# A change to a kernel

A Trainium2 kernel in Tile. Each change is traced through the code before it is run; then its result is given, and at the end why.

## The inputs

From the reference program:

~~~python
kernel_name = 'mk_decoder_postln_d2_seqx_r4_93d3ae'
~~~

The reference program's inputs, by name, type and shape:

~~~text
x: float32 [4, 512, 256]
ctx_1024: float32 [4, 512, 256]
mask_BxSxS2_bk1: bool [4, 512, 512]
L0_attn_fwd_in_proj_w: float32 [1024, 256]
L0_attn_fwd_conv_w: float32 [512, 4]
L0_attn_fwd_conv_b: float32 [512]
L0_attn_fwd_x_proj_w: float32 [48, 512]
L0_attn_fwd_dt_proj_w: float32 [512, 16]
L0_attn_fwd_dt_proj_b: float32 [512]
L0_attn_fwd_A_log: float32 [512, 16]
L0_attn_fwd_D: float32 [512]
L0_attn_fwd_out_proj_w: float32 [256, 512]
L0_attn_bwd_in_proj_w: float32 [1024, 256]
L0_attn_bwd_conv_w: float32 [512, 4]
L0_attn_bwd_conv_b: float32 [512]
L0_attn_bwd_x_proj_w: float32 [48, 512]
L0_attn_bwd_dt_proj_w: float32 [512, 16]
L0_attn_bwd_dt_proj_b: float32 [512]
L0_attn_bwd_A_log: float32 [512, 16]
L0_attn_bwd_D: float32 [512]
L0_attn_bwd_out_proj_w: float32 [256, 512]
L0_attn_ln_gamma: float32 [256]
L0_attn_ln_beta: float32 [256]
L0_xattn_w_q: float32 [16, 256, 64]
L0_xattn_w_k: float32 [16, 256, 64]
L0_xattn_w_v: float32 [16, 256, 64]
L0_xattn_w_o: float32 [1024, 256]
L0_xattn_b_o: float32 [256]
L0_xattn_gamma: float32 [256]
L0_xattn_beta: float32 [256]
L0_ffn_shared_up: float32 [1, 256, 1024]
L0_ffn_shared_down: float32 [1, 1024, 256]
L0_ffn_routed_up: float32 [8, 256, 1024]
L0_ffn_routed_down: float32 [8, 1024, 256]
L0_ffn_router_w: float32 [256, 8]
L1_attn_Wq: float32 [256, 256]
L1_attn_bq: float32 [256]
L1_attn_Wk: float32 [256, 256]
L1_attn_bk: float32 [256]
L1_attn_Wv: float32 [256, 256]
L1_attn_bv: float32 [256]
L1_attn_Wo: float32 [256, 256]
L1_attn_bo: float32 [256]
L1_attn_Wq_lsr: float32 [16, 16, 32]
L1_attn_Wk_lsr: float32 [16, 16, 32]
L1_xattn_W_Q: float32 [16, 256, 16]
L1_xattn_W_K: float32 [16, 256, 16]
L1_xattn_W_V: float32 [16, 256, 16]
L1_xattn_g_w: float32 [256, 256]
L1_xattn_g_b: float32 [256]
L1_xattn_out_w: float32 [256, 256]
L1_xattn_out_b: float32 [256]
L1_ffn_t_emb: float32 [4, 256]
L1_ffn_sw1: float32 [256, 512]
L1_ffn_sb1: float32 [512]
L1_ffn_sw3: float32 [256, 512]
L1_ffn_sb3: float32 [512]
L1_ffn_sw2: float32 [512, 256]
L1_ffn_sb2: float32 [256]
L1_ffn_w1: float32 [8, 256, 256]
L1_ffn_b1: float32 [8, 256]
L1_ffn_w2: float32 [8, 256, 256]
L1_ffn_b2: float32 [8, 256]
~~~

## The kernel

This version passes the check below. Parts that the changes do not touch are left out, as marked.

~~~python
from contextlib import ExitStack
import numpy as np
import concourse.bass as bass
import concourse.tile as tile
from concourse import mybir
from concourse._compat import with_exitstack
F32 = mybir.dt.float32
R32 = mybir.dt.float32r
U8 = mybir.dt.uint8
BF = mybir.dt.bfloat16
U32 = mybir.dt.uint32
I32 = mybir.dt.int32
# ... lines 13 to 15 left out
PSUM = bass.MemoryType.PSUM
B, S, D = 4, 512, 256
NT = B * S
P = 128
TB = S // P
DI, NST, DTR = 512, 16, 16
NH = 16
NTB = NT // P
NE = 8
NTILE = 2 * NTB + NE - 1
BIG = -1.0e30
EPS = 1e-5
class K:
    pass
# ... lines 30 to 37 left out
def load_row(nc, pool, ap, n, name):
    t = pool.tile([P, n], F32, name=name)
    nc.scalar.dma_start(out=t, in_=ap.partition_broadcast(P))
    return t
def load_w(nc, pool, ap, name, tag=None):
    kdim, n = ap.shape
    t = pool.tile([P, kdim // P, n], F32, name=name, tag=tag or name)
    nc.sync.dma_start(out=t, in_=ap.rearrange("(c p) n -> p c n", p=P))
    return t
def rstd_of(nc, pool, var, n, power, eps, name, k):
    v = pool.tile([P, n], F32, name=name + "_v")
    nc.gpsimd.tensor_scalar(v, var, eps, None, ALU.add)
    r = pool.tile([P, n], F32, name=name + "_r")
    nc.gpsimd.tensor_tensor(r, v, power[:, 0:n], ALU.pow)
    return r
def layernorm4(nc, k, y, out, name):
    mv = k.small.tile([P, TB, 2], F32, name="ln_mv")
    for i in range(TB):
        st = k.small.tile([P, 6], F32, name="ln_st")
        nc.vector.bn_stats(st, y[:, i, :])
        nc.vector.bn_aggr(mv[:, i, :], st)
# ... lines 59 to 66 stand in the diff
            nc.tensor.transpose(ps[:, i * P : (i + 1) * P], x[:, i, c * P : (c + 1) * P], k.ident)
        if c % 2:
            nc.scalar.copy(xT[:, c, :], ps)
        else:
            nc.vector.tensor_copy(xT[:, c, :], ps)
    return xT
def mamba_weights(nc, tc, k, pool, a):
    k.mw = []
    for d in ("fwd", "bwd"):
        w = K()
        w.xp = load_w(nc, pool, a[d + "_x_projT"], d + "_xp")
        w.dtb = load_col(nc, pool, a[d + "_dt_b"], 4, d + "_dtb")
        w.Dc = load_col(nc, pool, a[d + "_D"], 4, d + "_Dc")
        w.cw = pool.tile([P, 4, 4], F32, name=d + "_cw")
        nc.sync.dma_start(out=w.cw, in_=a[d + "_conv_w"].rearrange("(c p) n -> p c n", p=P))
        w.cb = load_col(nc, pool, a[d + "_conv_b"], 4, d + "_cb")
        nc.vector.tensor_scalar(w.cw, w.cw, 0.5, None, ALU.mult)
        nc.vector.tensor_scalar(w.cb, w.cb, 0.5, None, ALU.mult)
        w.A = pool.tile([P, 4, NST], F32, name=d + "_A")
        nc.sync.dma_start(out=w.A, in_=a[d + "_A_log"].rearrange("(c p) n -> p c n", p=P))
        nc.scalar.activation(w.A, w.A, AF.Exp)
        nc.vector.tensor_scalar(w.A, w.A, -1.0, None, ALU.mult)
        k.mw.append(w)
def mamba_pre(nc, tc, k, a, b, di, m, big, med, ps, dram):
    w = k.mw[di]
    inp = a[("fwd", "bwd")[di] + "_in_projT"]
    m.wx = med.tile([P, 2, DI], F32, name="m_wx")
    nc.sync.dma_start(out=m.wx, in_=inp[:, 0:DI].rearrange("(c p) n -> p c n", p=P))
    m.xT = med.tile([P, 2, S], F32, name="m_xT", bufs=2)
    src = a["xT"] if di == 0 else a["xTr"]
# ... lines 97 to 104 stand in the diff
        for kk in range(2):
            nc.tensor.matmul(pp, lhsT=m.wx[:, kk, c * P : (c + 1) * P], rhs=m.xT[:, kk, :], start=kk == 0, stop=kk == 1)
        xa = med.tile([P, S], F32, name="m_xa", bufs=2)
        nc.scalar.activation(xa, pp, AF.Identity, scale=w.cw[:, c, 3:4], bias=w.cb[:, c : c + 1])
        for s in range(1, 4):
            nc.vector.scalar_tensor_tensor(xa[:, s:], pp[:, : S - s], w.cw[:, c, 3 - s : 4 - s], xa[:, s:], ALU.mult, ALU.add)
        th = med.tile([P, S], F32, name="m_th", bufs=2)
# ... lines 112 to 117 stand in the diff
    dlb = med.tile([48, S], F32, name="m_dlb", tag="m_th", bufs=2)
    nc.scalar.copy(dlb, pd)
    m.bd = dram.tile([NST, S], F32, name="m_bd")
    nc.sync.dma_start(out=m.bd, in_=dlb[16:32, :])
    yield
    pt = ps.tile([P, TB, NST], F32, name="m_pt", tag="mpp", bufs=1)
    for i in range(TB):
        nc.tensor.transpose(pt[:, i, :], dlb[32:48, i * P : (i + 1) * P], k.ident[32:48, 32:48])
    m.C = med.tile([P, TB, NST], F32, name="m_C", bufs=2)
    nc.scalar.copy(m.C, pt)
    m.dt = big.tile([P, 4, S], F32, name="m_dt", bufs=2)
    w1 = big.tile([P, 4, S], F32, name="m_w1", tag="m_dtx", bufs=2)
    for c in range(4):
        pq = ps.tile([P, S], F32, name="m_pq", tag="mpp", bufs=1)
        nc.tensor.matmul(pq, lhsT=dtp[:, c * P : (c + 1) * P], rhs=dlb[0:16, :], start=True, stop=True)
        nc.scalar.activation(m.dt[:, c, :], pq, AF.Relu, bias=w.dtb[:, c : c + 1])
# ... lines 134 to 136 left out
        nc.scalar.activation(w1[:, c, :], u, AF.Identity, bias=1.0)
        nc.vector.scalar_tensor_tensor(u, w1[:, c, :], 1.0, u, ALU.subtract, ALU.subtract)
        nc.gpsimd.tensor_tensor(m.dt[:, c, :], m.dt[:, c, :], u, ALU.subtract)
        yield
    nc.scalar.activation(w1, w1, AF.Ln)
    nc.vector.tensor_tensor(m.dt, m.dt, w1, ALU.add)
# ... lines 143 to 145 left out
def mamba_scan(nc, tc, k, a, di, m, big, med, ps):
    w = k.mw[di]
    acc = big.tile([P, TB, DI], F32, name="m_acc")
# ... lines 149 to 155 left out
    for n in range(NST + 1):
        if n < NST:
            Bb = med.tile([P, S], F32, name="m_Bb", bufs=2)
            nc.sync.dma_start(out=Bb, in_=m.bd[n, :].partition_broadcast(P))
            h = big.tile([P, 4, S], F32, name="m_h", bufs=2)
        for c in range(4):
# ... lines 162 to 168 left out
            if n > 0:
                ht = ps.tile([P, DI], F32, name="m_ht", tag="mht", bufs=2)
                for cc in range(4):
                    nc.tensor.transpose(ht[:, cc * P : (cc + 1) * P], hp[:, cc, c * P : (c + 1) * P], k.ident)
                late.append((n - 1, c, ht))
            if len(late) > 1 or n == NST and c == 3:
                add(*late.pop(0))
# ... lines 176 to 180 left out
def mamba_out(nc, tc, k, a, di, m, med, ps):
    w = k.mw[di]
    for c in range(4):
        yt = ps.tile([P, S], F32, name="m_yt", tag="mht", bufs=2)
        for i in range(TB):
            nc.tensor.transpose(yt[:, i * P : (i + 1) * P], m.acc[:, i, c * P : (c + 1) * P], k.ident)
        nc.vector.scalar_tensor_tensor(m.xc[:, c, :], m.xc[:, c, :], w.Dc[:, c : c + 1], yt, ALU.mult, ALU.add)
    yield
    wo = med.tile([P, 4, D], F32, name="m_wo", tag="m_wx")
    nc.sync.dma_start(out=wo, in_=a[("fwd", "bwd")[di] + "_out_projT"].rearrange("(c p) n -> p c n", p=P))
    for c in range(4):
        pz = ps.tile([P, S], F32, name="m_pz", tag="mpp", bufs=1)
        for kk in range(2):
            nc.tensor.matmul(pz, lhsT=m.wz[:, kk, c * P : (c + 1) * P], rhs=m.xT[:, kk, :], start=kk == 0, stop=kk == 1)
# ... lines 195 to 200 left out
    yo = med.tile([P, TB, D], F32, name=f"m_yo{di}")
# ... lines 202 to 222 left out
def softmax_rows(nc, k, sp, n, bias, scale, smp, small, name, z, bufs=3):
    sm = smp.tile([P, 512], F32, name=name + "_sm", bufs=bufs)
    mx = small.tile([P, 1], F32, name=name + "_mx")
# ... lines 226 to 232 left out
def xattn_keys(nc, k, a, kv, wp, med, ps):
    wk, wv = load_w(nc, wp, a["x_wk"], "x_wk"), load_w(nc, wp, a["x_wv"], "x_wv")
    for b in range(B):
        ctxT = med.tile([P, 2, S], F32, name="x_ctxT")
        nc.sync.dma_start(out=ctxT, in_=a["ctxT"][:, b, :].rearrange("(c p) t -> p c t", p=P))
        for c in range(8):
            pk = ps.tile([P, S], F32, name="x_pk", tag="kv")
# ... lines 240 to 246 left out
            for n, t in enumerate((hi, lo)):
                nc.sync.dma_start(out=kv.k[n, b, c], in_=t.bitcast(F32))
        for i in range(TB):
            v = med.tile([P, 2, S], F32, name="x_vw")
            for c in range(2):
                pv = ps.tile([P, S], F32, name="x_pv", tag="kv")
# ... lines 253 to 256 left out
            nc.sync.dma_start(out=kv.v[b, i], in_=v.rearrange("p c n -> p (c n)"))
def xattn(nc, tc, k, a, b, kv, xin, big, med, ps, xout):
    xT = to_T(nc, k, xin, "x_xT", med, ps, "xps", psum_bufs={"bufs": 2})
# ... lines 260 to 263 left out
    cnt = k.small.tile([P, TB], F32, name="x_cnt")
# ... lines 265 to 269 left out
    nc.sync.dma_start(out=cb, in_=a["ctx"][b].rearrange("(i p) d -> p i d", p=P))
# ... lines 271 to 277 left out
    def values(hg):
        v = big.tile([P, TB, D], F32, name="x_v", bufs=2)
        nc.sync.dma_start(out=v, in_=kv.v[b, :, :, hg * D : (hg + 1) * D].rearrange("i p n -> p i n"))
        return v
    def queries(pair, dst):
        h2 = pair % 2
        pq = ps.tile([P, S], F32, name="x_pq", tag="xps", bufs=2)
        for kk in range(2):
            nc.tensor.matmul(pq, lhsT=wt["x_wq"][:, kk, h2 * P : (h2 + 1) * P], rhs=xT[:, kk, :], start=kk == 0, stop=kk == 1)
# ... lines 287 to 292 left out
        for e in range(2):
# ... lines 294 to 297 left out
            st.append(t)
        dst["q"] = st
        yield
    def keys(pair):
        st = []
        for e in range(2):
            t = med.tile([P, S], R32, name="x_sk", bufs=4)
            for half in range(2):
                nc.sync.dma_start(out=t.bitcast(F32)[64 * half : 64 * half + 64, :], in_=kv.k[0, b, pair, 64 * e : 64 * e + 64, :])
            st.append(t)
        lo = med.tile([P, S], R32, name="x_kl", bufs=2)
        nc.sync.dma_start(out=lo.bitcast(F32), in_=kv.k[1, b, pair])
        return st, lo
    def prepare(pair, dst):
        if pair % 2 == 0:
            load("x_wq", pair // 2)
            dst["v"] = values(pair // 2)
        dst["k"], dst["kl"] = keys(pair)
        yield from queries(pair, dst)
    def settle(pair, z, pa, oT):
# ... lines 318 to 323 stand in the diff
        for i in range(TB):
            nc.tensor.transpose(pz[:, i * P : (i + 1) * P], zr[:, i, :, :].rearrange("p h d -> p (h d)"), k.ident)
        zT = med.tile([P, S], F32, name="x_zT", tag="x_zr")
        nc.scalar.copy(zT, pz)
        yield
        nc.vector.tensor_tensor(oT[:, h2, :], pa, zT, ALU.mult)
        if h2:
            wo = wt["x_wo"]
            yield
            yield
            for j in range(2):
                po = ps.tile([P, 2, D], F32, name="x_po", tag="xtp", bufs=2)
                for i in range(2):
                    t0 = (2 * j + i) * P
                    for hh in range(2):
                        nc.tensor.matmul(po[:, i, :], lhsT=oT[:, hh, t0 : t0 + P], rhs=wo[:, hh, :], start=hh == 0, stop=hh == 1)
                nc.vector.tensor_tensor(cb[:, 2 * j : 2 * j + 2, :], po, cb[:, 2 * j : 2 * j + 2, :], ALU.add)
                yield
    cur, pend = {}, iter(())
    for _ in prepare(0, cur):
        yield
    for pair in range(8):
        nxt = {}
        pre = prepare(pair + 1, nxt) if pair < 7 else iter(())
# ... lines 348 to 354 left out
        z = k.small.tile([P, TB, 2], F32, name="x_z")
        ex, pts = {}, {}
        def score(i, e):
# ... lines 358 to 362 left out
            ex[i, e] = softmax_rows(nc, k, sp, S, mb[:, i, :], 0.125, med, k.small, "x", z[:, i, e : e + 1])
# ... lines 364 to 374 left out
        for i in range(TB + 2):
# ... lines 376 to 382 left out
            next(pend, None)
            if i in (1, 2):
                next(pre, None)
# ... lines 386 to 390 left out
    for _ in pend:
        pass
    mv = k.small.tile([P, TB, 2], F32, name="ln_mv")
    for i in range(TB):
        st = k.small.tile([P, 6], F32, name="ln_st")
        nc.vector.bn_stats(st, cb[:, i, :])
        nc.vector.bn_aggr(mv[:, i, :], st)
    sd = k.small.tile([P, TB], F32, name="x_sd")
    nc.gpsimd.tensor_scalar(sd, mv[:, :, 1], float(D) / (D - 1), None, ALU.mult)
    s2 = k.small.tile([P, TB], F32, name="x_s2")
# ... lines 401 to 410 left out
def route(nc, k, lg, keep, pool, ps):
    mx = keep.tile([P, NTB, NE], F32, name="rt_mx")
    m1 = pool.tile([P, NTB], F32, name="rt_m1")
    nc.vector.tensor_reduce(m1, lg, AX.X, ALU.max)
    pr = pool.tile([P, NTB, NE], F32, name="rt_pr")
    nc.vector.tensor_tensor(pr, lg, bc(m1, NE, 2), ALU.subtract)
# ... lines 417 to 419 left out
    nc.vector.tensor_tensor(pr, pr, bc(m1, NE, 2), ALU.mult)
    ix = pool.tile([P, NTB, NE], U32, name="rt_ix")
# ... lines 422 to 426 left out
    oh = pool.tile([P, 2, NE, NTB], F32, name="rt_oh")
    io = k.iota8[:, 0:NE].unsqueeze(2).to_broadcast([P, NE, NTB])
    for s in range(2):
        nc.vector.tensor_tensor(oh[:, s, :, :], io, bc(ixf[:, :, s], NE, 1), ALU.is_equal)
    sel = pool.tile([P, NE * NTB], F32, name="rt_sel")
# ... lines 432 to 435 left out
    tot = pool.tile([P, 2, NE * NTB], F32, name="rt_tot")
    nc.vector.tensor_copy(tot, pp)
    cum = pool.tile([P, NE * NTB], F32, name="rt_cum")
    nc.vector.tensor_tensor_scan(cum, k.seg, tot[:, 1, :], 0.0, ALU.mult, ALU.add)
    cnt = cum.rearrange("p (e t) -> p e t", t=NTB)[:, :, NTB - 1]
    g1 = pool.tile([P, NE, NTB], F32, name="rt_g1")
    nc.vector.tensor_tensor(g1, bc(cnt, NTB, 2), bc(k.iota128, NE, 1), ALU.is_gt)
    nt = pool.tile([P, NE], F32, name="rt_nt")
    nc.vector.tensor_reduce(nt, g1, AX.X, ALU.add)
    end = pool.tile([P, NE], F32, name="rt_end")
    nc.vector.tensor_tensor_scan(end, k.ones[:, 0:NE], nt, 0.0, ALU.mult, ALU.add)
    st = pool.tile([P, NE], F32, name="rt_st")
    nc.vector.tensor_tensor(st, end, nt, ALU.subtract)
    nc.vector.tensor_scalar(st, st, float(P), None, ALU.mult)
    nc.vector.tensor_tensor(cum, cum, tot[:, 1, :], ALU.subtract)
    nc.vector.tensor_tensor(cum, cum, tot[:, 0, :], ALU.add)
    c3 = cum.rearrange("p (e t) -> p e t", t=NTB)
    nc.vector.tensor_tensor(c3, c3, bc(st, NTB, 2), ALU.add)
    slot = keep.tile([P, 2, NTB], U32, name="rt_slot")
    sf = pool.tile([P, 2, NTB], F32, name="rt_sf")
    for s in range(2):
        nc.vector.tensor_tensor(oh[:, s, :, :], oh[:, s, :, :], c3, ALU.mult)
        nc.vector.tensor_reduce(sf[:, s, :], oh[:, s, :, :].rearrange("p e t -> p t e"), AX.X, ALU.add)
    nc.vector.tensor_copy(slot, sf)
    te = pool.tile([P, NTILE, NE], F32, name="rt_te")
    nc.vector.tensor_tensor(te, bc(end, NTILE, 1), bc(k.iota8[:, 0:NTILE], NE, 2), ALU.is_le)
    ef = pool.tile([P, NTILE], F32, name="rt_ef")
    nc.vector.tensor_reduce(ef, te, AX.X, ALU.add)
    nc.vector.tensor_scalar(ef, ef, float(NE - 1), None, ALU.min)
# ... lines 465 to 495 stand in the diff
                nc.tensor.matmul(pg[:, i, :], lhsT=xT[:, kk, i * P : (i + 1) * P], rhs=wr[:, kk, :], start=kk == 0, stop=kk == 1)
        nc.vector.tensor_copy(lg[:, b * TB : (b + 1) * TB, :], pg)
        xTs.append(xT)
    def shared_up(j):
        xT, i = xTs[j // TB], j % TB
        h = med.tile([P, 8, P], F32, name="f_h", tag="f_hT", bufs=2)
        for f in range(0, 8, 4):
            pu = ps.tile([P, 4, P], F32, name="f_pu", tag="fup", bufs=2)
            for ff in range(4):
                for kk in range(2):
                    nc.tensor.matmul(pu[:, ff, :], lhsT=sup[:, kk, (f + ff) * P : (f + ff + 1) * P], rhs=xT[:, kk, i * P : (i + 1) * P], start=kk == 0, stop=kk == 1)
            nc.scalar.activation(h[:, f : f + 4, :], pu, AF.Gelu)
        return h
    def shared_down(j, h):
# ... lines 510 to 516 stand in the diff
    sc = []
    for j in range(NTB):
        for s in range(2):
            g = nc.gpsimd.indirect_dma_start(out=xrt, out_offset=bass.IndirectOffsetOnAxis(ap=m.slot[:, s, j : j + 1], axis=0), in_=xs[j // TB][:, j % TB, :], in_offset=None)
            for o in sc:
                tc.declare_no_dep(g.ins, o, reason="slots are distinct")
            sc.append(g.ins)
    h = shared_up(0)
    for j in range(NTB):
# ... lines 526 to 536 stand in the diff
            nc.tensor.transpose(pt[:, c, :], xt[:, c * P : (c + 1) * P], k.ident)
        xT = med.tile([P, 2, P], F32, name="f_xtT", bufs=2)
# ... lines 539 to 545 stand in the diff
                nc.tensor.matmul(pu, lhsT=xT[:, kk, :], rhs=wu[:, bass.ds(er, 1), kk, f * S : (f + 1) * S], start=kk == 0, stop=kk == 1)
            nc.scalar.activation(h[:, f, :], pu, AF.Gelu)
        return h
    def turn(h):
        hT = med.tile([P, 8, P], F32, name="f_hT", bufs=2)
        for f in range(2):
            ph = ps.tile([P, TB, P], F32, name="f_ph", tag="fht", bufs=2)
            for c in range(4):
                nc.tensor.transpose(ph[:, c, :], h[:, f, c * P : (c + 1) * P], k.ident)
            if f:
                nc.scalar.copy(hT[:, 4 * f : 4 * f + 4, :], ph)
            else:
                nc.vector.tensor_copy(hT[:, 4 * f : 4 * f + 4, :], ph)
        return hT
    def reduce(j, er, hT):
# ... lines 561 to 567 stand in the diff
    er, h = nx[0], expand(*nx)
    nx = fetch(1)
    for j in range(NTILE):
        hT = turn(h)
        e0 = er
        if j + 1 < NTILE:
            er, h = nx[0], expand(*nx)
        if j + 2 < NTILE:
            nx = fetch(j + 2)
        reduce(j, e0, hT)
        yield
def ffn_gather(nc, k, m, accd, yrt, xs, pool):
    for b in range(B):
        nc.sync.dma_start(out=xs[b], in_=accd[b * S : (b + 1) * S, :].rearrange("(i p) d -> p i d", p=P))
        for i in range(TB):
            for s in range(2):
                j = b * TB + i
                g = pool.tile([P, D], F32, name="f_g", bufs=4)
                nc.gpsimd.indirect_dma_start(out=g, out_offset=None, in_=yrt, in_offset=bass.IndirectOffsetOnAxis(ap=m.slot[:, s, j : j + 1], axis=0))
                nc.vector.scalar_tensor_tensor(xs[b][:, i, :], g, m.gate[:, j, s : s + 1], xs[b][:, i, :], ALU.mult, ALU.add)
            yield
        layernorm4(nc, k, xs[b], xs[b], "f_ln")
        yield
def setw(nc, k, pool, a, mats, cols, rows):
    for n in mats:
        setattr(k, n, load_w(nc, pool, a[n], n))
    for n, c in cols:
        setattr(k, n, load_col(nc, pool, a[n], c, n))
    for n in rows:
        setattr(k, n, load_row(nc, pool, a[n], D, n))
def set_consts(nc, k, pool, a, names):
    for n, m in names:
        t = pool.tile([P, m], F32, name="c_" + n)
        nc.sync.dma_start(out=t, in_=a["c_" + n])
        setattr(k, n, t)
def make_vpad(nc, pool, name, n):
    out = []
    for i in range(n):
        t = pool.tile([P, TB, 8, 2, 32], F32, name=f"{name}{i}")
        nc.gpsimd.memset(t, 0.0)
# ... lines 608 to 623 stand in the diff
        t = pool.tile([P, TB, D], F32, name="r_" + n)
        nc.sync.dma_start(out=t, in_=a["c_" + n].rearrange("(i p) d -> p i d", p=P))
        setattr(k, n, t)
    set_consts(nc, k, pool, a, (("tri", P), ("bdm", P), ("eo", 2)))
def glu_weights(nc, k, pool, a):
    setw(nc, k, pool, a, ("g_s1", "g_s3", "g_s2"), (("g_b1s", 4), ("g_b3s", 4)), ("g_b2s",))
    nc.vector.tensor_scalar(k.g_s2, k.g_s2, 0.5, None, ALU.mult)
    k.g_b1h = pool.tile([P, 4], F32, name="g_b1h")
    nc.vector.tensor_scalar(k.g_b1h, k.g_b1s, 0.5, None, ALU.mult)
    k.w1 = pool.tile([P, 8, 2, D], F32, name="g_w1")
    nc.sync.dma_start(out=k.w1, in_=a["g_w1"].rearrange("e (c p) n -> p e c n", p=P))
    k.w2 = pool.tile([P, 8, 2, D], F32, name="g_w2")
    nc.sync.dma_start(out=k.w2, in_=a["g_w2"].rearrange("e (c p) n -> p e c n", p=P))
    nc.vector.tensor_scalar(k.w2, k.w2, 0.25, None, ALU.mult)
    k.gb1 = pool.tile([P, 8, 2], F32, name="g_gb1")
    nc.sync.dma_start(out=k.gb1, in_=a["g_b1"].rearrange("e (c p) -> p e c", p=P))
    k.bias2 = pool.tile([P, 8, D], F32, name="g_bias2")
def glu_bias(nc, k, pool, a):
    b2 = pool.tile([P, 8, D], F32, name="g_b2", bufs=1)
    nc.scalar.dma_start(out=b2, in_=a["g_b2"].partition_broadcast(P))
# ... lines 644 to 649 left out
def fill_vpad(nc, vp, i, src, bias):
    sv = src.rearrange("p (g e d) -> p g e d", g=8, e=2)
    for e in range(2):
        dst = vp[:, i, :, e, e * 16 : e * 16 + 16]
        if bias is None:
# ... lines 655 to 658 left out
def l1_project(nc, tc, k, x, m, med, ps, dram):
    m.xT = to_T(nc, k, x, "a_xT", med, ps, "pre", bufs=1)
# ... lines 661 to 663 left out
    for wt, bt, nm in ((k.a_wq, k.a_bq, "q"), (k.a_wk, k.a_bk, "k")):
        qT = med.tile([P, 2, S], F32, name="a_T" + nm, bufs=1)
        qTs.append(qT)
        for c in range(2):
            pq = ps.tile([P, S], F32, name="a_pq", tag="pre")
            for kk in range(2):
                nc.tensor.matmul(pq, lhsT=wt[:, kk, c * P : (c + 1) * P], rhs=m.xT[:, kk, :], start=kk == 0, stop=kk == 1)
            nc.scalar.activation(qT[:, c, :], pq, AF.Identity, bias=bt[:, c : c + 1])
            yield
        m.d.append(dram.tile([2, NH, 32, S], F32, name="a_d" + nm))
    for c in range(4):
        for side in range(2):
            pq = ps.tile([P, S], F32, name="a_pq", tag="pre")
            nc.tensor.matmul(pq, lhsT=k.lsr[side][:, c, :], rhs=qTs[side][:, c // 2, :], start=True, stop=True)
# ... lines 678 to 681 left out
            for n, t in enumerate((hi, lo)):
                nc.sync.dma_start(out=m.d[side][n, 4 * c : 4 * c + 4, :, :].rearrange("r p t -> (r p) t"), in_=t.bitcast(F32))
            yield
def l1_stacks(nc, m, c4, big):
    st = []
    for side, parts in enumerate(((0, 1, 0), (0, 0, 1))):
        t = big.tile([96, 4, S], R32, name="a_s" + "qk"[side], bufs=3)
        for n, part in enumerate(parts):
            nc.sync.dma_start(out=t.bitcast(F32)[32 * n : 32 * n + 32, :, :], in_=m.d[side][part, 4 * c4 : 4 * c4 + 4, :, :].rearrange("r p t -> p r t"))
        st.append(t)
    return st
def l1_values(nc, k, m, ps):
    for j in range(2):
        pv = ps.tile([P, 2, D], F32, name="a_pv", tag="pre")
        for i in range(2):
            t0 = (2 * j + i) * P
            for kk in range(2):
                nc.tensor.matmul(pv[:, i, :], lhsT=m.xT[:, kk, t0 : t0 + P], rhs=k.a_wv[:, kk, :], start=kk == 0, stop=kk == 1)
            fill_vpad(nc, m.v, 2 * j + i, pv[:, i, :], k.a_bv)
        yield
def l1_out(nc, k, m, x, ps):
    nc.gpsimd.tensor_tensor(x, x, bc(k.a_bo, TB, 1), ALU.add)
    yield
    for j in range(2):
        two = slice(2 * j, 2 * j + 2)
        po = ps.tile([P, 2, D], F32, name="a_po", tag="pre")
        for i in range(2):
            t0 = (2 * j + i) * P
            for c in range(2):
                nc.tensor.matmul(po[:, i, :], lhsT=m.oT[:, c, t0 : t0 + P], rhs=k.a_wo[:, c, :], start=c == 0, stop=c == 1)
# ... lines 712 to 715 left out
def l1_heads(nc, tc, k, ms, st, big, med, ps, LAG=2):
    cells = [(b, c4, r, i) for b in range(B) for c4 in range(4) for r in range(4) for i in range(TB)]
    ex, pts = {}, {}
    def score(b, c4, r, i):
        m = ms[b]
        if c4 == r == i == 0:
            m.z = k.small.tile([P, TB, NH], F32, name="a_z", bufs=2)
# ... lines 723 to 728 left out
        ex[b, c4, r, i] = softmax_rows(nc, k, sp[:, 0:n], n, k.cmask[:, S - n : S], 1.0 / np.sqrt(32.0).item(), med, k.small, "a", m.z[:, i, h : h + 1], bufs=6)
    def turn(b, c4, r, i):
# ... lines 731 to 733 left out
        e = ex.pop((b, c4, r, i))
# ... lines 735 to 746 left out
    def settle(m, c8):
        zs = k.small.tile([P, TB, 8], F32, name="a_zs", bufs=2)
# ... lines 749 to 814 left out
def ret_query(nc, tc, k, x, m, big, med, ps):
    xT = to_T(nc, k, x, "r_xT", med, ps, "rp", bufs=1)
# ... lines 817 to 819 left out
    for ip in range(2):
        rotate(nc, k, med, ret_proj(nc, ps, xT, k.r_wq, ip), k.cosq, k.sinq, ip, qx)
        yield
        pg = ret_proj(nc, ps, xT, k.r_gw, ip)
# ... lines 824 to 836 left out
def ret_norm(nc, k, x, m, ret, ip, med, ps):
# ... lines 838 to 842 left out
    mu = k.small.tile([P, 2 * NH], F32, name="r_mu", bufs=2)
# ... lines 844 to 850 left out
    va = k.small.tile([P, 2 * NH], F32, name="r_va", bufs=2)
    nc.vector.tensor_reduce(va, g(sq), AX.X, ALU.add)
    nc.gpsimd.tensor_scalar(va, va, 4.0 / 16, 4.0 * EPS, ALU.mult, ALU.add)
    rs = k.small.tile([P, 2 * NH], F32, name="r_rs", bufs=2)
# ... lines 855 to 872 left out
def ret_mix(nc, tc, k, x, m, big, med, ps):
# ... lines 874 to 877 left out
    for t in range(len(cells) + 1):
# ... lines 879 to 889 left out
        if t > 0:
            ip, c, g = cells[t - 1]
            if g == 0:
                pr = ps.tile([P, 2 * P], F32, name="r_pr", tag="pr")
                for n, i in enumerate(i for i in (2 * ip, 2 * ip + 1) if i > 0):
# ... lines 895 to 899 left out
            if g == 3:
# ... lines 901 to 903 left out
                if c == 1:
                    norms.append(ret_norm(nc, k, x, m, ret, ip, med, ps))
        for n in norms:
            next(n, None)
    for n in norms:
        for _ in n:
# ... lines 910 to 912 left out
def l1_ffn(nc, tc, k, b2, xTb, big, med, ps, out):
# ... lines 914 to 930 left out
    for r in range(8):
        xr = [xTb[:, kk, r::8] for kk in range(2)]
        hr = []
        for e in ((3 * r) % 8, (3 * r + 7) % 8):
            pe = ps.tile([P, 2, P], F32, name="g_pe", tag="aps")
            hh = med.tile([P, 2, P], F32, name="g_hh", bufs=4)
            for f in range(2):
                for kk in range(2):
                    nc.tensor.matmul(pe[:, f, :], lhsT=k.w1[:, e, kk, f * P : (f + 1) * P], rhs=xr[kk], start=kk == 0, stop=kk == 1)
                nc.scalar.activation(hh[:, f, :], pe[:, f, :], AF.Gelu, bias=k.gb1[:, e, f : f + 1])
            hr.append((e, hh))
        py = ps.tile([P, D], F32, name="g_py", tag="aps")
# ... lines 943 to 946 left out
        for n, (e, hh) in enumerate(hr):
# ... lines 948 to 951 left out
        st = k.small.tile([P, 6], F32, name="g_st")
        nc.vector.bn_stats(st, y)
        mv = k.small.tile([P, 2], F32, name="g_mv")
        nc.vector.bn_aggr(mv, st)
        rs = rstd_of(nc, k.small, mv[:, 1:2], 1, k.nhalf, EPS, "g", k)
# ... lines 957 to 959 left out
def body(ctx, tc, a, stage=6, src=None, frm=0):
    nc = tc.nc
    k = K()
    const = ctx.enter_context(tc.tile_pool(name="const", bufs=1))
    for n in ("ident", "rev"):
        t = const.tile([P, P], F32, name="c_" + n)
        nc.sync.dma_start(out=t, in_=a["c_" + n])
        setattr(k, n, t)
# ... lines 968 to 972 left out
    k.ln_b = load_row(nc, const, a["ln_b"], D, "ln_b")
    dram1 = ctx.enter_context(tc.tile_pool(name="dram1", bufs=1, space=bass.MemoryType.DRAM))
    x2d = dram1.tile([NT, D], F32, name="x2d")
    rows = lambda t, b: t[b * S : (b + 1) * S, :].rearrange("(i p) d -> p i d", p=P)
    outf = a["out"].rearrange("b s d -> (b s) d")
    def drive(g, n):
        for _ in range(n):
            if next(g, False) is False:
                return
    def opener(stack, prefix):
        def pool(name, bufs=1, **kw):
            if kw.get("space") != bass.MemoryType.DRAM:
                kw["reuse_waits"] = "tile"
            return stack.enter_context(tc.tile_pool(name=prefix + name, bufs=bufs, **kw))
        return pool
    end = lambda: iter(())
# ... lines 989 to 994 stand in the diff
        wp = pool("w0", 1)
        dram = pool("dram", 2, space=bass.MemoryType.DRAM)
        kv = K()
        kv.k = dram1.tile([2, B, 8, P, S], F32, name="kvk")
        kv.v = dram1.tile([B, TB, P, 1024], F32, name="kvv")
        xattn_weights(nc, k, wp, a)
        mstack = ExitStack()
        mpool = opener(mstack, "m")
        right = dict(side="right")
        mwp, mbig, mmed = mpool("w", **right), mpool("big", **right), mpool("med", **right)
        mps = mpool("ps", space=PSUM, **right)
        mamba_weights(nc, tc, k, mwp, a)
        kstack = ExitStack()
        kpool = opener(kstack, "k")
        kg = xattn_keys(nc, k, a, kv, kpool("w"), kpool("med", 2), kpool("ps", 3, space=PSUM))
        x1, ms = {}, {}
        def pre(it):
# ... lines 1012 to 1039 stand in the diff
            nx = pre(it + 1) if it < last else end()
            for n, c in mamba_scan(nc, tc, k, a, it % 2, ms[it], mbig, mmed, mps):
                if c == 0:
                    drive(out, 1)
                if c == 2 and n >= 4:
                    drive(nx, 1)
# ... lines 1046 to 1052 stand in the diff
                xpool = opener(c1, "x")
                x.big, x.med = xpool("big"), xpool("med")
                x.ps = xpool("ps", space=PSUM)
            drive(nx, 99)
# ... lines 1057 to 1067 stand in the diff
    def shared_psum(pool, bufs):
        ps = pool("ps", space=PSUM)
# ... lines 1070 to 1100 stand in the diff
    with ExitStack() as c:
# ... lines 1102 to 1107 stand in the diff
            ms[b].v = vpad[b % 2]
        def project(b):
            if b < B:
                yield from l1_project(nc, tc, k, xa[b], ms[b], med, psa, adram)
                yield from l1_values(nc, k, ms[b], psa)
# ... lines 1113 to 1119 stand in the diff
            stacks(1)
            pg, og, LAG = end(), end(), 2
            for n in l1_heads(nc, tc, k, ms, st, big, med, psa, LAG):
                b, q = divmod(n, 64)
                drive(gg, 1 if n % 2 else 0)
                if q == LAG and b > 0:
                    og = l1_out(nc, k, ms[b - 1], xa[b - 1], psa)
                if q == 12:
                    pg = project(b + 1)
                if q % 2:
                    drive(og, 1)
                else:
                    drive(pg, 1)
                if q % 16 == 1:
# ... lines 1134 to 1140 stand in the diff
    gpool = opener(cg, "g")
    glu_weights(nc, k, gpool("w", side="right"), a)
    with ExitStack() as c:
        pool = opener(c, "r")
        big, med = pool("big"), pool("med", 2)
        psr = shared_psum(pool, {"rp": 3, "ss": 3, "pr": 2})
        k.r_vpad = make_vpad(nc, pool("v"), "r_vpad", 2)
        ms = [K() for _ in range(B)]
        def lead(b):
            yield from ret_ctx(nc, tc, k, a, b, ms[b], big, med, psr)
            yield from ret_query(nc, tc, k, xa[b], ms[b], big, med, psr)
        if frm < 5:
            drive(lead(0), 99)
        for b in range(B if frm < 5 else 0):
            nx = lead(b + 1) if b + 1 < B else end()
            for _ in ret_mix(nc, tc, k, xa[b], ms[b], big, med, psr):
                drive(nx, 1)
            drive(nx, 99)
    cr.close()
    if stage == 5:
        cg.close()
        return finish(xa)
    with cg:
        big, med = gpool("big"), gpool("med", 2)
        psg = shared_psum(gpool, {"aps": 8})
        glu_bias(nc, k, med, a)
        for b2 in range(2):
            xTb = big.tile([P, 2, 2 * S], F32, name="g_xTb", bufs=1)
            for bb in range(2):
                for c in range(2):
                    pt = psg.tile([P, S], F32, name="g_pt", tag="aps")
                    for i in range(TB):
                        nc.tensor.transpose(pt[:, i * P : (i + 1) * P], xa[2 * b2 + bb][:, i, c * P : (c + 1) * P], k.ident)
                    nc.scalar.copy(xTb[:, c, bb * S : bb * S + S], pt)
            l1_ffn(nc, tc, k, b2, xTb, big, med, psg, outf)
def constants():
# ... lines 1177 to 1191 left out
    c["cmask"] = cm
# ... lines 1193 to 1207 left out
def layout(i):
    T = lambda v: np.transpose(np.asarray(v))
    f = lambda n: np.asarray(i[n])
    x, ctx = f("x"), f("ctx_1024")
    d = {
        "x": x,
        "xT": np.transpose(x, (2, 0, 1)),
        "xTr": np.transpose(x[:, ::-1, :], (2, 0, 1)),
        "ctx": ctx,
        "ctxT": np.transpose(ctx, (2, 0, 1)),
        "mask": f("mask_BxSxS2_bk1"),
    }
    for q in ("fwd", "bwd"):
        p = f"L0_attn_{q}_"
        d[q + "_in_projT"] = T(i[p + "in_proj_w"])
        d[q + "_x_projT"] = T(i[p + "x_proj_w"])
        d[q + "_dt_projT"] = T(i[p + "dt_proj_w"])
# ... lines 1225 to 1236 left out
    d["f_sup"], d["f_sdn"] = f("L0_ffn_shared_up")[0], f("L0_ffn_shared_down")[0]
    d["f_rup"], d["f_rdn"], d["f_router"] = f("L0_ffn_routed_up"), f("L0_ffn_routed_down"), f("L0_ffn_router_w")
    for n in "qkvo":
        d["a_w" + n] = T(i["L1_attn_W" + n])
        d["a_b" + n] = f("L1_attn_b" + n)
    d["a_lq"], d["a_lk"] = f("L1_attn_Wq_lsr"), f("L1_attn_Wk_lsr")
# ... lines 1243 to 1253 left out
def kernel(**inputs):
# ... lines 1255 to 1261 left out
    a["out"] = nc.dram_tensor("out_0_dram", (B, S, D), F32, kind="ExternalOutput").ap()
# ... lines 1263 to 1266 left out
~~~

## The check

Each version is built for the chip and then run in the instruction-level simulator with its race detector on. The run must end, and the outputs must be finite and agree with the reference within bounds. A version can fail by a data race, a semaphore race, a deadlock, NaN or inf, wrong values, a read of memory that it has not written, or a refusal by the build. The simulator fills memory that was never written with NaN and refuses most reads of bytes that still belong to an earlier tile. Tile gives a tile its slot at its first write; tiles of one tag take their slots in the order in which the code first writes them, while other ready work may be reordered; a deadlock over slots is found when the kernel is built.

## Change 1, to the kernel above

~~~diff
--- before.py
+++ after.py
@@ -59,8 +59,8 @@
     r = rstd_of(nc, k.small, mv[:, :, 1], TB, k.nhalf, EPS, "ln", k)
     for i in range(TB):
         nc.vector.tensor_scalar(out[:, i, :], y[:, i, :], mv[:, i, 0:1], r[:, i : i + 1], ALU.subtract, ALU.mult)
-def to_T(nc, k, x, name, pool, psum, tag, bufs=None, psum_bufs={}):
-    xT = pool.tile([P, D // P, S], F32, name=name, tag=name, bufs=bufs)
+def to_T(nc, k, x, name, pool, psum, tag, bufs=None, psum_bufs={}, tag_=None):
+    xT = pool.tile([P, D // P, S], F32, name=name, tag=tag_ or name, bufs=bufs)
     for c in range(D // P):
         ps = psum.tile([P, S], F32, name=name + "_ps", tag=tag, **psum_bufs)
         for i in range(TB):
@@ -97,8 +97,6 @@
     nc.sync.dma_start(out=m.xT, in_=src[:, b, :].rearrange("(c p) t -> p c t", p=P))
     m.wz = med.tile([P, 2, DI], F32, name="m_wz")
     nc.sync.dma_start(out=m.wz, in_=inp[:, DI:].rearrange("(c p) n -> p c n", p=P))
-    dtp = med.tile([DTR, DI], F32, name="m_dtp")
-    nc.sync.dma_start(out=dtp, in_=a[("fwd", "bwd")[di] + "_dt_projT"])
     m.xc = big.tile([P, 4, S], F32, name="m_xc", bufs=2)
     for c in range(4):
         pp = ps.tile([P, S], F32, name="m_pp", tag="mpp", bufs=1)
@@ -112,6 +110,8 @@
         nc.scalar.activation(th, xa, AF.Tanh)
         nc.vector.scalar_tensor_tensor(m.xc[:, c, :], th, 1.0, xa, ALU.add, ALU.mult)
         yield
+    dtp = med.tile([DTR, DI], F32, name="m_dtp", tag="m_xa", bufs=2)
+    nc.sync.dma_start(out=dtp, in_=a[("fwd", "bwd")[di] + "_dt_projT"])
     pd = ps.tile([48, S], F32, name="m_pd", tag="mpp", bufs=1)
     for c in range(4):
         nc.tensor.matmul(pd, lhsT=w.xp[:, c, :], rhs=m.xc[:, c, :], start=c == 0, stop=c == 3)
@@ -318,6 +318,7 @@
         h2 = pair % 2
         nc.vector.reciprocal(z, z)
         nc.vector.tensor_tensor(z, z, bc(cnt, 2, 2), ALU.add)
+        kv.mark = z[0:1, 0, 0:1]
         zr = med.tile([P, TB, 2, 64], F32, name="x_zr")
         nc.scalar.copy(zr, z.unsqueeze(3).to_broadcast([P, TB, 2, 64]))
         pz = ps.tile([P, S], F32, name="x_pz", tag="xtp", bufs=2)
@@ -465,31 +466,30 @@
     ei = pool.tile([P, NTILE], I32, name="rt_ei")
     nc.vector.tensor_copy(ei, ef)
     return mx, slot, ei
-def ffn(nc, tc, k, a, x2d, accd, xs, xrt, yrt, m, wp, early, keep, med, ps):
-    rows = lambda t, b: t[b * S : (b + 1) * S, :].rearrange("(i p) d -> p i d", p=P)
-    wr = wp.tile([P, 2, NE], F32, name="f_wr")
-    nc.sync.dma_start(out=wr, in_=a["f_router"].rearrange("(c p) e -> p c e", p=P))
-    for b in range(B):
-        nc.sync.dma_start(out=xs[b], in_=rows(x2d, b))
+def ffn_start(nc, k, a, m, wp, shp, xs, x2d):
+    m.wr = wp.tile([P, 2, NE], F32, name="f_wr")
+    nc.sync.dma_start(out=m.wr, in_=a["f_router"].rearrange("(c p) e -> p c e", p=P))
     set_consts(nc, k, wp, a, (("iota8", NTILE), ("upper", P), ("ones", P), ("seg", P), ("iota128", NTB)))
-    wu = wp.tile([P, NE, 2, 1024], F32, name="f_wu")
+    m.wu = wp.tile([P, NE, 2, 1024], F32, name="f_wu")
+    m.sup = shp.tile([P, 2, 1024], F32, name="f_sup", tag="w0")
+    m.sdn = shp.tile([P, 8, D], F32, name="f_sdn", tag="w1")
+def ffn_up(nc, a, m, e, mark):
+    t, n = ((m.sup, a["f_sup"]), (m.sdn, a["f_sdn"]))[e] if e < 2 else (m.wu[:, e - 2, :, :], a["f_rup"][e - 2])
+    nc.gpsimd.tensor_copy(t[0:1, 0, 0:1], mark)
+    nc.sync.dma_start(out=t, in_=n.rearrange("(c p) n -> p c n", p=P))
+def ffn(nc, tc, k, a, accd, xs, xrt, yrt, m, wp, keep, med, ps):
+    wr, wu = m.wr, m.wu
     wd = wp.tile([P, NE, 8, D], F32, name="f_wd")
-    up = lambda t: t.rearrange("(c p) n -> p c n", p=P)
-    def load_expert(e):
-        nc.sync.dma_start(out=wu[:, e, :, :], in_=up(a["f_rup"][e]))
-        nc.sync.dma_start(out=wd[:, e, :, :], in_=up(a["f_rdn"][e]))
-    sup, sdn = wu[:, NE - 1, :, :], wd[:, NE - 1, :, :]
-    nc.sync.dma_start(out=sup, in_=up(a["f_sup"]))
-    nc.sync.dma_start(out=sdn, in_=up(a["f_sdn"]))
-    z = med.tile([P, D], F32, name="f_z", tag="f_xt", bufs=4)
+    sup, sdn = m.sup, m.sdn
+    z = med.tile([P, D], F32, name="f_z", tag="f_xt", bufs=3)
     nc.gpsimd.memset(z, 0.0)
     nc.scalar.dma_start(out=xrt.rearrange("(j p) d -> p j d", p=P), in_=bc(z, NTILE, 1))
-    for e in range(NE - 1):
-        load_expert(e)
+    for e in range(NE):
+        nc.sync.dma_start(out=wd[:, e, :, :], in_=a["f_rdn"][e].rearrange("(c p) n -> p c n", p=P))
     lg = med.tile([P, NTB, NE], F32, name="f_lg")
     xTs = []
     for b in range(B):
-        xT = to_T(nc, k, xs[b], "f_xT", early, ps, "fpt", bufs=4)
+        xT = to_T(nc, k, xs[b], "f_xT", med, ps, "fpt", bufs=4, tag_="f_hr")
         pg = ps.tile([P, TB, NE], F32, name="f_pg", tag="fpd")
         for i in range(TB):
             for kk in range(2):
@@ -510,7 +510,7 @@
         pd = ps.tile([P, D], F32, name="f_pd", tag="fpd")
         for f in range(8):
             nc.tensor.matmul(pd, lhsT=h[:, f, :], rhs=sdn[:, f, :], start=f == 0, stop=f == 7)
-        y = med.tile([P, D], F32, name="f_y", tag="f_yt", bufs=3)
+        y = med.tile([P, D], F32, name="f_y", tag="f_yt", bufs=2)
         nc.vector.scalar_tensor_tensor(y, xs[j // TB][:, j % TB, :], 2.0, pd, ALU.mult, ALU.add)
         nc.scalar.dma_start(out=accd[j * P : (j + 1) * P, :], in_=y)
     m.gate, m.slot, ei = route(nc, k, lg, keep, med, ps)
@@ -526,11 +526,10 @@
         hn = shared_up(j + 1) if j + 1 < NTB else None
         shared_down(j, h)
         h = hn
-    load_expert(NE - 1)
     yield
     def fetch(j):
         er = nc.tensor.value_load(ei[0:1, j : j + 1], min_val=0, max_val=NE - 1)
-        xt = med.tile([P, D], F32, name="f_xt", bufs=4)
+        xt = med.tile([P, D], F32, name="f_xt", bufs=3)
         nc.sync.dma_start(out=xt, in_=xrt[j * P : (j + 1) * P, :])
         pt = ps.tile([P, 2, P], F32, name="f_pt", tag="fpt")
         for c in range(2):
@@ -539,7 +538,7 @@
         nc.vector.tensor_copy(xT, pt)
         return er, xT
     def expand(er, xT):
-        h = med.tile([P, 2, S], F32, name="f_hr", bufs=2)
+        h = med.tile([P, 2, S], F32, name="f_hr", bufs=4)
         for f in range(2):
             pu = ps.tile([P, S], F32, name="f_pr", tag="fup", bufs=2)
             for kk in range(2):
@@ -561,7 +560,7 @@
         pd = ps.tile([P, D], F32, name="f_pdr", tag="fpd")
         for f in range(8):
             nc.tensor.matmul(pd, lhsT=hT[:, f, :], rhs=wd[:, bass.ds(er, 1), f, :], start=f == 0, stop=f == 7)
-        yt = med.tile([P, D], F32, name="f_yt", bufs=3)
+        yt = med.tile([P, D], F32, name="f_yt", bufs=2)
         nc.vector.tensor_copy(yt, pd)
         nc.sync.dma_start(out=yrt[j * P : (j + 1) * P, :], in_=yt)
     nx = fetch(0)
@@ -608,16 +607,23 @@
         out.append(t)
     return out
 def attn_weights(nc, k, pool, a):
-    setw(nc, k, pool, a, ("a_wq", "a_wk", "a_wv", "a_wo"), (("a_bq", 2), ("a_bk", 2)), ("a_bv", "a_bo"))
-    k.lsr = []
-    for n in ("a_lq", "a_lk"):
-        t = pool.tile([P, 4, P], F32, name=n)
-        nc.gpsimd.memset(t, 0.0)
+    w = pool.tile([P, 4, 2, D], F32, name="a_w", tag="w0")
+    for i, n in enumerate("qkvo"):
+        nc.sync.dma_start(out=w[:, i, :, :], in_=a["a_w" + n].rearrange("(c p) n -> p c n", p=P))
+        setattr(k, "a_w" + n, w[:, i, :, :])
+    r = pool.tile([P, 1540], F32, name="a_r", tag="w1")
+    k.lsr = [r[:, 512 * i : 512 * i + 512].rearrange("p (c n) -> p c n", c=4) for i in range(2)]
+    k.a_bv, k.a_bo = r[:, 1024:1280], r[:, 1280:1536]
+    k.a_bq, k.a_bk = r[:, 1536:1538], r[:, 1538:1540]
+    nc.gpsimd.memset(r[:, 0:1024], 0.0)
+    for t, n in zip(k.lsr, ("a_lq", "a_lk")):
         for h in range(NH):
             c, i = h // 8 * 2 + h % 2, h % 8 // 2
             nc.sync.dma_start(out=t[(h % 8) * 16 : (h % 8) * 16 + 16, c, i * 32 : i * 32 + 32], in_=a[n][h])
-        k.lsr.append(t)
-    set_consts(nc, k, pool, a, (("cmask", S),))
+    for t, n in ((k.a_bv, "a_bv"), (k.a_bo, "a_bo")):
+        nc.scalar.dma_start(out=t, in_=a[n].partition_broadcast(P))
+    for t, n in ((k.a_bq, "a_bq"), (k.a_bk, "a_bk")):
+        nc.sync.dma_start(out=t, in_=a[n].rearrange("(c p) -> p c", p=P))
 def ret_weights(nc, k, pool, a):
     setw(nc, k, pool, a, ("r_wq", "r_wk", "r_wv", "r_gw", "r_ow"), (), ("r_gb", "r_ob"))
     for n in ("cosq", "sinq", "cosk", "sink"):
@@ -989,6 +995,7 @@
     def finish(xs):
         for b in range(B):
             nc.sync.dma_start(out=rows(outf, b), in_=xs[b])
+    cu, ca = ExitStack(), ExitStack()
     with ExitStack() as c1:
         pool = lambda name, bufs, **kw: c1.enter_context(tc.tile_pool(name=name, bufs=bufs, **kw))
         k.small = pool("small0", 8)
@@ -1012,28 +1019,33 @@
             ms[it] = K()
             return mamba_pre(nc, tc, k, a, it // 2, it % 2, ms[it], mbig, mmed, mps, dram)
         def attend(b):
-            x2 = x.med.tile([P, TB, D], F32, name="x2", tag="x_xT")
+            x2 = x.med.tile([P, TB, D], F32, name="x2", tag="x_xT") if b < B - 1 or stage <= 2 else xa[b]
             yield from xattn(nc, tc, k, a, b, kv, x1[b], x.big, x.med, x.ps, x2)
-            nc.sync.dma_start(out=rows(outf if stage == 2 else x2d, b), in_=x2)
+            if b < B - 1 or stage <= 2:
+                nc.sync.dma_start(out=rows(outf if stage == 2 else x2d, b), in_=x2)
             yield
         if src is None:
             drive(pre(0), 99)
         else:
             x2d = src
-        xg, out = end(), end()
+        xs_, out = [], end()
+        def step(n):
+            while n and xs_:
+                if next(xs_[0], False) is False:
+                    xs_.pop(0)
+                else:
+                    n -= 1
         last = 2 * B - 1
         def close(it):
-            nonlocal xg
             yield from mamba_out(nc, tc, k, a, it % 2, ms[it], mmed, mps)
             if it % 2:
                 b = it // 2
-                drive(xg, 999)
-                x1[b] = x.med.tile([P, TB, D], F32, name="x1", bufs=1)
+                x1[b] = x.med.tile([P, TB, D], F32, name="x1", bufs=2)
                 mamba_post(nc, tc, k, a, b, ms[it - 1].yo, ms[it].yo, mmed, mps, x1[b])
                 if stage == 1:
                     nc.sync.dma_start(out=rows(outf, b), in_=x1[b])
                 else:
-                    xg = attend(b)
+                    xs_.append(attend(b))
             yield
         x = K()
         for it in range(2 * B if src is None else 0):
@@ -1046,7 +1058,7 @@
                 if it < 2:
                     drive(kg, 1 if c % 2 else 0)
                 elif c != 1:
-                    drive(xg, 1)
+                    step(1)
             if it == 1:
                 drive(kg, 999)
                 kstack.close()
@@ -1057,11 +1069,28 @@
             out = close(it)
         drive(out, 99)
         mstack.close()
-        drive(xg, 999)
+        xp = ctx.enter_context(tc.tile_pool(name="xp", bufs=1, side="right", reuse_waits="tile"))
+        xa = [xp.tile([P, TB, D], F32, name=f"xa{b}") for b in range(B)]
+        small = opener(ctx, "l")("small", 4, side="right")
+        shp = opener(ca, "a")("w", side="right")
+        fm = K()
+        ffn_start(nc, k, a, fm, opener(cu, "f")("up", side="right"), shp, xa, x2d)
+        while len(xs_) > 1:
+            step(1)
+        for b in range(B - 1):
+            nc.sync.dma_start(out=xa[b], in_=rows(x2d, b))
+        old, e = kv.mark, 0
+        while xs_:
+            step(1)
+            if e < NE + 2 and kv.mark is not old:
+                for _ in range(2 if e else 3):
+                    if e < NE + 2:
+                        ffn_up(nc, a, fm, e, kv.mark)
+                        e += 1
+                old = kv.mark
     if stage <= 2:
+        cu.close()
         return
-    xp = ctx.enter_context(tc.tile_pool(name="xp", bufs=1))
-    xa = [xp.tile([P, TB, D], F32, name=f"xa{b}") for b in range(B)]
     if frm >= 3:
         for b in range(B):
             nc.sync.dma_start(out=xa[b], in_=rows(src, b))
@@ -1070,31 +1099,20 @@
         p = K()
         p.tile = lambda s, d, name, tag: ps.tile(s, d, name=name, tag=tag, bufs=bufs[tag])
         return p
-    k.small = opener(ctx, "l")("small", 4)
-    fm = K()
+    k.small = small
     xrt = dram1.tile([NTILE * P, D], F32, name="xrt")
     yrt = dram1.tile([NTILE * P, D], F32, name="yrt")
     accd = dram1.tile([NT, D], F32, name="accd")
-    cf, ca = ExitStack(), ExitStack()
-    apool = opener(ca, "a")
-    keep = apool("keep", side="right")
+    keep = opener(ctx, "f")("keep")
     gg = end()
-    with cf:
-        fpool = opener(cf, "f")
-        ce = ExitStack()
+    with ExitStack() as cf:
         if frm < 3:
-            fw = fpool("w")
-            fg = ffn(nc, tc, k, a, x2d, accd, xa, xrt, yrt, fm, fw, opener(ce, "f")("early", side="right"), keep, fpool("med"), fpool("ps", 2, space=PSUM))
+            fpool = opener(cf, "f")
+            fg = ffn(nc, tc, k, a, accd, xa, xrt, yrt, fm, fpool("down"), keep, fpool("med"), fpool("ps", 2, space=PSUM))
             next(fg)
-        ce.close()
-        attn_weights(nc, k, apool("w", side="right"), a)
-        if frm < 3:
+            attn_weights(nc, k, shp, a)
             drive(fg, 99)
-            gg = ffn_gather(nc, k, fm, accd, yrt, xa, keep)
-    if stage == 3:
-        drive(gg, 99)
-        ca.close()
-        return finish(xa)
+    cu.close()
     cr = ExitStack()
     rpool = opener(cr, "r")
     ret_weights(nc, k, rpool("w"), a)
@@ -1102,6 +1120,10 @@
         pool = opener(c, "a")
         big, med, adram = pool("big"), pool("med"), pool("dram", 2, space=bass.MemoryType.DRAM)
         psa = shared_psum(pool, {"pre": 2, "asp": 3, "atp": 2, "apa": 1})
+        if frm < 3:
+            gg = ffn_gather(nc, k, fm, accd, yrt, xa, med)
+        if stage == 3:
+            drive(gg, 99)
         vpad = make_vpad(nc, pool("v"), "a_vpad", 2)
         st, ms = {}, [K() for _ in range(B)]
         for b in range(B):
@@ -1113,7 +1135,8 @@
         def stacks(g):
             if g < 4 * B:
                 st[g] = l1_stacks(nc, ms[g // 4], g % 4, big)
-        if frm < 4:
+        set_consts(nc, k, big, a, (("cmask", S),))
+        if frm < 4 and stage > 3:
             drive(gg, 5)
             drive(project(0), 99)
             stacks(0)
@@ -1134,7 +1157,7 @@
                     stacks(n // 16 + 2)
             drive(l1_out(nc, k, ms[B - 1], xa[B - 1], psa), 99)
     ca.close()
-    if stage == 4:
+    if stage in (3, 4):
         cr.close()
         return finish(xa)
     cg = ExitStack()
~~~

### Trace

1. Hunks in order.
   - `to_T` gains `tag_`.
   - `m_dtp` leaves its own tag for `m_xa` (bufs 2) and is loaded after the conv loop.
   - `settle` stores `kv.mark`, a [1,1] view of `z`.
   - `ffn` is split. `ffn_start` holds `f_wr`, constants, `f_wu`, and `f_sup`/`f_sdn` under tags `w0`/`w1`. `ffn_up` makes a GpSimd seed copy plus a DMA.
   - `f_xt` goes 4 to 3, `f_yt` 3 to 2, `f_hr` 2 to 4 and shared with `f_xT`. The late `load_expert` goes.
   - `attn_weights` packs into `w0`/`w1`; `cmask` moves to `big`.
   - `attend(3)` writes `xa[3]`. The list `xs_` replaces `xg`; `x1` has bufs 2.
   - `xp`, `small`, `shp` and `up` open on the right inside `c1`; `keep` goes left.
   - The gather uses the attention `med`; stage 3 exits later.

2. `m_dtp`: [16,512] F32 is 2048 bytes per partition, as is `m_xa`. Four `m_xa` tiles come first in `mamba_pre`, then dtp. Each `xa` ends with `m.xc`'s scalar_tensor_tensor, so dtp's slot frees without needing dtp. dtp's last reader is the c=3 `pq` matmul. Could a later tile of the same tag wait on dtp while dtp's reader waits on it? The next printed `m_xa` is in the next `mamba_pre`, after all four matmuls. The definition of `u` is in left-out lines 134 to 136, so its tag cannot be judged.

3. Closure `xa` in `attend`: could `attend(3)` run before `xa` exists? It is a generator appended by `close(7)`, which runs in `drive(out, 99)` after the scan loop. No `step` call follows until `xp` and `xa` are made. `while len(xs_) > 1` may spill into it, but `xa` is bound by then. For b 0 to 2, `b < B - 1` is true and `xa` is not touched.

4. `x1` with two slots: scans yield for n 0..16 and c 0..3, presumably 68 times, and `step(1)` runs on three of four, so 51 per iteration. `attend(0)` starts in it=2, and `x1[2]` is created by `close(5)`, driven in it=6. That gives about 204 steps for `attend(0)`. Its loop has 8 pairs of 6 trips, so it ends first unless it yields over four times a trip; the yields sit in left-out lines. Attends run in FIFO order, so the `x_xT` tag is still taken sequentially.

5. Does `kv.mark` always change enough to load everything? At the last loop `xs_` holds only `attend(3)`. At most one step of it may be spent earlier, before its first settle. The eight settles make eight new views, each passing a yield. Loads by mark: 3, 5, 7, 9, 10. Index 0 is `sup`, 1 is `sdn`, 2..9 are `wu[:, 0..7]`. All ten are emitted by the fifth mark. `old = kv.mark` exists since earlier attends set it.

6. `ffn_up` operands: `t[0:1, 0, 0:1]` is [1,1] for [P,2,1024], [P,8,256] and `wu[:, e-2]`. The mark is [1,1] in SBUF, F32, written by VectorE's add with cnt before. GpSimd reads and writes SBUF only. The DMA then covers the seeded word: a write after write, which the tracker orders. f_sup is 256×1024 (c=2), f_sdn 1024×256 (c=8), f_rup[e] 256×1024. The mark is read before the next pair's z, and the tracker sees that read as an access to `z`, so it is not stale.

7. Sources of `xa`: b 0..2 come from `x2d`, written by attend 0..2 and all emitted by the end of `while len(xs_) > 1`. `xa[3]` comes straight from `xattn`. `ffn` no longer loads from `x2d`, so the missing row block 3 is never read. The gather reloads `xa[b]` from `accd`, whose old readers (scatter, transpose, shared_down) are tracked.

8. `f_hr` sharing: `xT` is [P,2,512], as is `h`. Four `f_xT` tiles fill the four slots. Their last readers are shared_up for j=3,7,11,15, all before `expand(0)`. `shared_up` itself takes `f_hT`, so nothing waits on `f_hr` there. `f_yt` with 2 and `f_xt` with 3 only tighten rotation: each yt is released by its own output DMA, each xt by its transposes, and neither needs a later tile.

9. `w0`/`w1` reuse: w is 4·2·256·4 = 8192 bytes, equal to sup. r is 1540·4 = 6160, under sdn's 8192. `attn_weights` follows `next(fg)`, whose yield stands after the shared loop, so every sup and sdn reader is already emitted. The memset waits in GpSimd's queue for shared_down; the scatters stand before it, and shared_down needs nothing behind it. Sync's a_w loads wait for PE work whose inputs were issued earlier. No cycle forms.

10. Views in r: lsr 0..511 and 512..1023, bv 1024..1279, bo 1280..1535, bq 1536..1537, bk 1538..1539. They are disjoint, and every byte is written before use; lsr gets memset then DMAs. `wt[:, kk, ...]`, `bt[:, c:c+1]` and `k.lsr[side][:, c, :]` keep their shapes. `cmask` is loaded before `l1_heads`.

11. Pool stack: the right side after `mstack.close()` holds xp, small, shp, up. `cu` closes first, then `ca`, then `g` opens on the right. On the left, `c1` closes before `keep`, then cf, r, a. Each side is last in, first out. The gather has 20 yields, and odd n give 129 drives after the first 5, so it ends before `med` closes.

12. Space in the FFN phase, in KiB: wu 64, wd 64, sup and sdn 16, xa 16. `med` main tags: xt 3, hr 16, hT 8, xtT 2, yt 2, giving 31. Printed routing tiles come to about 7.5, constants, wr and keep about 3. Sum about 198 before const, small and left-out tiles, against about 208. Is the growth dangerous? The old version had 128, early 16, xa 16, main tags 25, and `f_g` 4 in keep. The new adds 6 and drops 4, and early's 16 becomes shp's 16: net +2 KiB. The byte total cannot be formed with lines 968 to 972 and part of `route` out.

13. Space elsewhere: during mamba, x1 adds 4 KiB and dtp returns 2. During attention, cmask and slot padding add about 2. During the last xattn the right side holds about 100 KiB where the mamba pools stood. Their printed tiles (h, dt, dtx, xc at 16 each, acc 8, med about 36) take more.

14. Forecast: no ordering, addressing or value fault follows from the printed lines. The riskiest new access is the early write of `sup`/`sdn`/`wu` into old mamba space with their later handover to `a_w`/`a_r`. It closes with `reuse_waits` on `up` and `w` and the yield after the shared loop. What remains is the tight SBUF total and the unseen tag of `u`. A pass is the likelier result.

Verdict before the run: it passes the check (chance of passing: 77 in 100).

### Result

The version passed the check.

## Why change 1 passed

A near version produced NaN or inf:

~~~text
NonfiniteError: x2d_72 has 131072 nan elements, 100%
~~~

From that version to this one (the hunks that bear on the fault; 8 others are left out):

~~~diff
--- before.py
+++ after.py
@@ -466,25 +467,24 @@
     nc.vector.tensor_copy(ei, ef)
     return mx, slot, ei
-def ffn_up(nc, k, a, m, wp, xs, x2d):
+def ffn_start(nc, k, a, m, wp, shp, xs, x2d):
     m.wr = wp.tile([P, 2, NE], F32, name="f_wr")
-    nc.gpsimd.dma_start(out=m.wr, in_=a["f_router"].rearrange("(c p) e -> p c e", p=P))
+    nc.sync.dma_start(out=m.wr, in_=a["f_router"].rearrange("(c p) e -> p c e", p=P))
     set_consts(nc, k, wp, a, (("iota8", NTILE), ("upper", P), ("ones", P), ("seg", P), ("iota128", NTB)))
     m.wu = wp.tile([P, NE, 2, 1024], F32, name="f_wu")
-    nc.gpsimd.dma_start(out=m.wu[:, NE - 1, :, :], in_=a["f_sup"].rearrange("(c p) n -> p c n", p=P))
-    for b in range(B - 1):
-        nc.gpsimd.dma_start(out=xs[b], in_=x2d[b * S : (b + 1) * S, :].rearrange("(i p) d -> p i d", p=P))
-    for e in range(NE - 1):
-        nc.gpsimd.dma_start(out=m.wu[:, e, :, :], in_=a["f_rup"][e].rearrange("(c p) n -> p c n", p=P))
+    m.sup = shp.tile([P, 2, 1024], F32, name="f_sup", tag="w0")
+    m.sdn = shp.tile([P, 8, D], F32, name="f_sdn", tag="w1")
+def ffn_up(nc, a, m, e, mark):
+    t, n = ((m.sup, a["f_sup"]), (m.sdn, a["f_sdn"]))[e] if e < 2 else (m.wu[:, e - 2, :, :], a["f_rup"][e - 2])
+    nc.gpsimd.tensor_copy(t[0:1, 0, 0:1], mark)
+    nc.sync.dma_start(out=t, in_=n.rearrange("(c p) n -> p c n", p=P))
 def ffn(nc, tc, k, a, accd, xs, xrt, yrt, m, wp, keep, med, ps):
     wr, wu = m.wr, m.wu
     wd = wp.tile([P, NE, 8, D], F32, name="f_wd")
-    up = lambda t: t.rearrange("(c p) n -> p c n", p=P)
-    sup, sdn = wu[:, NE - 1, :, :], wd[:, NE - 1, :, :]
-    nc.sync.dma_start(out=sdn, in_=up(a["f_sdn"]))
+    sup, sdn = m.sup, m.sdn
     z = med.tile([P, D], F32, name="f_z", tag="f_xt", bufs=3)
     nc.gpsimd.memset(z, 0.0)
     nc.scalar.dma_start(out=xrt.rearrange("(j p) d -> p j d", p=P), in_=bc(z, NTILE, 1))
-    for e in range(NE - 1):
-        nc.sync.dma_start(out=wd[:, e, :, :], in_=up(a["f_rdn"][e]))
+    for e in range(NE):
+        nc.sync.dma_start(out=wd[:, e, :, :], in_=a["f_rdn"][e].rearrange("(c p) n -> p c n", p=P))
     lg = med.tile([P, NTB, NE], F32, name="f_lg")
     xTs = []
@@ -1067,8 +1073,20 @@
         xa = [xp.tile([P, TB, D], F32, name=f"xa{b}") for b in range(B)]
         small = opener(ctx, "l")("small", 4, side="right")
-        fup = opener(cu, "f")
+        shp = opener(ca, "a")("w", side="right")
         fm = K()
-        ffn_up(nc, k, a, fm, fup("up", side="right"), xa, x2d)
-        step(999)
+        ffn_start(nc, k, a, fm, opener(cu, "f")("up", side="right"), shp, xa, x2d)
+        while len(xs_) > 1:
+            step(1)
+        for b in range(B - 1):
+            nc.sync.dma_start(out=xa[b], in_=rows(x2d, b))
+        old, e = kv.mark, 0
+        while xs_:
+            step(1)
+            if e < NE + 2 and kv.mark is not old:
+                for _ in range(2 if e else 3):
+                    if e < NE + 2:
+                        ffn_up(nc, a, fm, e, kv.mark)
+                        e += 1
+                old = kv.mark
     if stage <= 2:
         cu.close()
~~~

The riskiest move is the read of `x2d` into `xa`, now emitted inside `c1`, where attends can still be suspended generators. `attend(b)` writes `rows(x2d, b)` for b 0 to 2 only when stepped to its end. Tile takes dependencies from the order in which the code issues accesses. A load issued before its writer is therefore not made to wait for it; the write is ordered behind the load instead.

The near version's `ffn_up` issued `nc.gpsimd.dma_start(out=xs[b], in_=x2d[...])` for b 0 to 2, and only afterwards ran `step(999)`. The message counts 131072 NaN elements, 100%. That is 512 × 256, one whole batch block of `x2d`, read before anything wrote it. The message does not name the block; likely it is b = 2, whose attend was still pending.

In this version `while len(xs_) > 1: step(1)` comes first. `attend(2)` leaves `xs_` only when exhausted, so its store is already issued, and then `nc.sync.dma_start(out=xa[b], in_=rows(x2d, b))` waits on it. Block 3 is never read from `x2d`, because `attend(3)` writes `xa[3]` itself. The deciding rule, dependencies from access history, is Tile's; the order comes from the code, the symptom from the message.

On a chip. No chip run of this version is shown, and a pass in the simulator leaves that open.

The trace in hindsight. The forecast was right. Step 7 decided it: it says the writes are "all emitted by the end of `while len(xs_) > 1`", which is the line that the near version lacked. Step 3 supports it with the spill into `attend(3)` after `xa` is bound. Step 14 names the handover of `sup`/`sdn`/`wu` as riskiest and does not rank the `x2d` read.

A number is false. Step 12: "Sum about 198"; its own addends give 64 + 64 + 16 + 16 + 31 + 7.5 + 3 = 201.5 KiB.

Steps 2 and 12 rested on left-out lines, and step 4 on an assumed yield count. Step 6's clause that the mark "is read before the next pair's z" is not shown either: the printed loop makes the next `x_z` before its `next(pend, None)`, and where `pend` is set is left out. Tile's tracking of that read carries that step's conclusion. The pass settles that the build found space, that the tag of `u` did no harm, and that two `x1` slots suffice.

To carry over. When loads of a DRAM tile are hoisted among generators that write it, check that each writer has been driven past its store before the load is issued, since Tile does not by itself make a load wait for a write that is issued later.
